# Phase 3 start-up: earlier work on tiles 0 to 2 among the weight jobs, a separate first-tile schedule on each engine, and a new unit order for the first tile

A Trainium2 kernel in raw Bass, reviewed for correctness before it was run.

## The reference

~~~python
import numpy as np
import jax
import jax.numpy as jnp
def _softmax(x, axis=-1):
    return jax.nn.softmax(x, axis=axis)
def _gelu(x):
    return jax.nn.gelu(x, approximate=True)
def _silu(x):
    return jax.nn.silu(x)
def _sigmoid(x):
    return jax.nn.sigmoid(x)
def _layernorm(x, axis=-1, eps=1e-05):
    m = jnp.mean(x, axis=axis, keepdims=True)
    v = jnp.var(x, axis=axis, keepdims=True)
    return (x - m) / jnp.sqrt(v + eps)
def _scatter_add(tgt, idx, src, axis=0):
    return tgt.at[idx].add(src)
def _segment_sum(src, seg, n):
    return jax.ops.segment_sum(src, seg, n)
kernel_name = 'mk_seq_preln_d1_jaxref_r2_9c740d'
def setup_inputs(seed: int=0):
    np.random.seed(seed)
    _w = jnp.asarray
    def _L0_attn_setup():
        import jax, jax.numpy as jnp
        import numpy as np
        D_MODEL, N_HEADS = (512, 16)
        D_H = D_MODEL // N_HEADS
        D_HR = D_H // 2
        D_LATENT = 128
        THETA = 10000.0
        def rope(x, theta=THETA):
            S, d = (x.shape[-2], x.shape[-1])
            inv = theta ** (-jnp.arange(0, d, 2, dtype=jnp.float32) / d)
            ang = jnp.arange(S, dtype=jnp.float32)[:, None] * inv
            cos, sin = (jnp.cos(ang), jnp.sin(ang))
            x1, x2 = (x[..., 0::2], x[..., 1::2])
            r1 = x1 * cos - x2 * sin
            r2 = x1 * sin + x2 * cos
            return jnp.stack([r1, r2], axis=-1).reshape(x.shape)
        key = jax.random.key(seed)
        ks = jax.random.split(key, 9)
        s = lambda fan_in: 1.0 / np.sqrt(fan_in)
        return {'x': jax.random.normal(ks[0], (4, 1024, D_MODEL), jnp.float32), 'W_DQ': jax.random.normal(ks[1], (D_MODEL, D_LATENT), jnp.float32) * s(D_MODEL), 'W_UQ': jax.random.normal(ks[2], (D_LATENT, N_HEADS * D_H), jnp.float32) * s(D_LATENT), 'W_QR': jax.random.normal(ks[3], (D_LATENT, N_HEADS * D_HR), jnp.float32) * s(D_LATENT), 'W_DKV': jax.random.normal(ks[4], (D_MODEL, D_LATENT), jnp.float32) * s(D_MODEL), 'W_UK': jax.random.normal(ks[5], (D_LATENT, N_HEADS * D_H), jnp.float32) * s(D_LATENT), 'W_UV': jax.random.normal(ks[6], (D_LATENT, N_HEADS * D_H), jnp.float32) * s(D_LATENT), 'W_KR': jax.random.normal(ks[7], (D_MODEL, D_HR), jnp.float32) * s(D_MODEL), 'W_O': jax.random.normal(ks[8], (N_HEADS * D_H, D_MODEL), jnp.float32) * s(N_HEADS * D_H)}
    _L0_attn_in = _L0_attn_setup()
    def _L0_ffn_setup():
        import jax, jax.numpy as jnp
        import numpy as np
        BLOCK = 16
        _GRID = jnp.array([0.0, 0.5, 1.0, 1.5, 2.0, 3.0, 4.0, 6.0], dtype=jnp.float32)
        _MID = jnp.array([0.25, 0.75, 1.25, 1.75, 2.5, 3.5, 5.0], dtype=jnp.float32)
        def fp4_quant_dequant(x):
            shape = x.shape
            xb = x.reshape(shape[:-1] + (shape[-1] // BLOCK, BLOCK))
            scale = jnp.max(jnp.abs(xb), axis=-1, keepdims=True) / 6.0
            scale = jnp.maximum(scale, jnp.float32(1e-12))
            xn = xb / scale
            idx = jnp.searchsorted(_MID, jnp.abs(xn))
            q = _GRID[idx] * jnp.sign(xn) * scale
            return q.reshape(shape)
        def fp4_linear(x, w):
            xq = fp4_quant_dequant(x)
            wq = fp4_quant_dequant(w)
            return jnp.einsum('bsk,nk->bsn', xq, wq)
        key = jax.random.key(seed)
        k1, k2, k3, k4 = jax.random.split(key, 4)
        H, I = (512, 1408)
        x = jax.random.normal(k1, (4, 2048, H), dtype=jnp.float32)
        w_gate = jax.random.normal(k2, (I, H), dtype=jnp.float32) * 0.02
        w_up = jax.random.normal(k3, (I, H), dtype=jnp.float32) * 0.02
        w_down = jax.random.normal(k4, (H, I), dtype=jnp.float32) * 0.02
        return {'x': x, 'w_gate': w_gate, 'w_up': w_up, 'w_down': w_down}
    _L0_ffn_in = _L0_ffn_setup()
    _d = {'L0_attn_x': _L0_attn_in['x'], 'L0_attn_W_DQ': _L0_attn_in['W_DQ'], 'L0_attn_W_UQ': _L0_attn_in['W_UQ'], 'L0_attn_W_QR': _L0_attn_in['W_QR'], 'L0_attn_W_DKV': _L0_attn_in['W_DKV'], 'L0_attn_W_UK': _L0_attn_in['W_UK'], 'L0_attn_W_UV': _L0_attn_in['W_UV'], 'L0_attn_W_KR': _L0_attn_in['W_KR'], 'L0_attn_W_O': _L0_attn_in['W_O'], 'L0_ffn_w_gate': _L0_ffn_in['w_gate'], 'L0_ffn_w_up': _L0_ffn_in['w_up'], 'L0_ffn_w_down': _L0_ffn_in['w_down']}
    _x0 = _d['L0_attn_x']
    _d['L0_attn_x'] = jax.random.normal(jax.random.fold_in(jax.random.key(seed), 1), (8, 1024, 512), dtype=_x0.dtype)
    del _x0
    return _d
def reference(L0_attn_x, L0_attn_W_DQ, L0_attn_W_UQ, L0_attn_W_QR, L0_attn_W_DKV, L0_attn_W_UK, L0_attn_W_UV, L0_attn_W_KR, L0_attn_W_O, L0_ffn_w_gate, L0_ffn_w_up, L0_ffn_w_down):
    def _L0_attn_ref(x, W_DQ, W_UQ, W_QR, W_DKV, W_UK, W_UV, W_KR, W_O):
        import jax, jax.numpy as jnp
        import numpy as np
        D_MODEL, N_HEADS = (512, 16)
        D_H = D_MODEL // N_HEADS
        D_HR = D_H // 2
        D_LATENT = 128
        THETA = 10000.0
        def rope(x, theta=THETA):
            S, d = (x.shape[-2], x.shape[-1])
            inv = theta ** (-jnp.arange(0, d, 2, dtype=jnp.float32) / d)
            ang = jnp.arange(S, dtype=jnp.float32)[:, None] * inv
            cos, sin = (jnp.cos(ang), jnp.sin(ang))
            x1, x2 = (x[..., 0::2], x[..., 1::2])
            r1 = x1 * cos - x2 * sin
            r2 = x1 * sin + x2 * cos
            return jnp.stack([r1, r2], axis=-1).reshape(x.shape)
        B, S, _ = x.shape
        d_qk = D_H + D_HR
        c_q = x @ W_DQ
        Qc = (c_q @ W_UQ).reshape(B, S, N_HEADS, D_H).transpose(0, 2, 1, 3)
        Qr = (c_q @ W_QR).reshape(B, S, N_HEADS, D_HR).transpose(0, 2, 1, 3)
        Qr = rope(Qr)
        c_kv = x @ W_DKV
        Kc = (c_kv @ W_UK).reshape(B, S, N_HEADS, D_H).transpose(0, 2, 1, 3)
        Kr = rope((x @ W_KR)[:, None, :, :])
        Kr = jnp.broadcast_to(Kr, (B, N_HEADS, S, D_HR))
        V = (c_kv @ W_UV).reshape(B, S, N_HEADS, D_H).transpose(0, 2, 1, 3)
        Q = jnp.concatenate([Qc, Qr], axis=-1)
        K = jnp.concatenate([Kc, Kr], axis=-1)
        scores = jnp.einsum('bhqd,bhkd->bhqk', Q, K)
        scores = jnp.clip(scores, -80.0, 80.0)
        causal = jnp.tril(jnp.ones((S, S), dtype=bool))
        scores = jnp.where(causal, scores, -jnp.inf)
        weights = jax.nn.softmax(scores / jnp.sqrt(jnp.float32(d_qk)), axis=-1)
        attn = jnp.einsum('bhqk,bhkd->bhqd', weights, V)
        attn = attn.transpose(0, 2, 1, 3).reshape(B, S, N_HEADS * D_H)
        return attn @ W_O
    def _L0_ffn_ref(x, w_gate, w_up, w_down):
        import jax, jax.numpy as jnp
        import numpy as np
        BLOCK = 16
        _GRID = jnp.array([0.0, 0.5, 1.0, 1.5, 2.0, 3.0, 4.0, 6.0], dtype=jnp.float32)
        _MID = jnp.array([0.25, 0.75, 1.25, 1.75, 2.5, 3.5, 5.0], dtype=jnp.float32)
        def fp4_quant_dequant(x):
            shape = x.shape
            xb = x.reshape(shape[:-1] + (shape[-1] // BLOCK, BLOCK))
            scale = jnp.max(jnp.abs(xb), axis=-1, keepdims=True) / 6.0
            scale = jnp.maximum(scale, jnp.float32(1e-12))
            xn = xb / scale
            idx = jnp.searchsorted(_MID, jnp.abs(xn))
            q = _GRID[idx] * jnp.sign(xn) * scale
            return q.reshape(shape)
        def fp4_linear(x, w):
            xq = fp4_quant_dequant(x)
            wq = fp4_quant_dequant(w)
            return jnp.einsum('bsk,nk->bsn', xq, wq)
        gate = fp4_linear(x, w_gate)
        y = fp4_linear(x, w_up)
        h = jax.nn.silu(gate) * y
        return fp4_linear(h, w_down)
    x = L0_attn_x
    x = x + _L0_attn_ref(_layernorm(x, axis=-1), L0_attn_W_DQ, L0_attn_W_UQ, L0_attn_W_QR, L0_attn_W_DKV, L0_attn_W_UK, L0_attn_W_UV, L0_attn_W_KR, L0_attn_W_O)
    x = x + _L0_ffn_ref(_layernorm(x, axis=-1), L0_ffn_w_gate, L0_ffn_w_up, L0_ffn_w_down)
    return x
_drawn_inputs = setup_inputs
def setup_inputs(seed=0):
    import zlib
    import numpy as np
    out = dict(_drawn_inputs(seed))
    spreads = {}
    factors = {}
    for name, (base, spread) in spreads.items():
        noise = np.random.default_rng([zlib.crc32(name.encode()), seed]).standard_normal(out[name].shape)
        drawn = base * np.exp(spread * noise) if base else spread * noise
        out[name] = jnp.asarray(drawn.astype(out[name].dtype))
    for name, factor in factors.items():
        out[name] = (out[name] * factor).astype(out[name].dtype)
    return out
~~~

## The kernel before

This version passed the check below.

Parts that the change does not touch are left out, as marked.

~~~python
from contextlib import ExitStack
import numpy as np
import concourse.bass as bass
from concourse import mybir
F32 = mybir.dt.float32
F32R = mybir.dt.float32r
I32 = mybir.dt.int32
U8 = mybir.dt.uint8
ALU = mybir.AluOpType
ACT = mybir.ActivationFunctionType
AX_X = mybir.AxisListType.X
P = 128
BANK = 512
S = 1024
D = 512
HEADS, DH, DR = 16, 32, 16
LAT = 128
DC = D // P
NI = 4
GROUPS = HEADS // NI
F = 1408
FC = F // P
QB = 16
LN_EPS = 1e-5
CLIP = 80.0
SCALE = 1.0 / float(np.sqrt(np.float32(DH + DR)))
P_MAX = float(np.exp(CLIP * SCALE))
P_MIN = float(np.exp(-CLIP * SCALE))
def rope_tables():
# ... lines 30 to 33 left out
    turn = np.tile(np.concatenate([-sin, sin]), (P // DR, 1))
    planes = [np.tile(-sin, (reps, 1)), np.tile(cos, (reps, 1)), np.tile(sin, (reps, 1)), turn]
# ... lines 36 to 38 left out
MAGIC = float(2 ** 22)
TIES = float(1.0 - 2.0 ** -23)
MIN_SCALE = float(np.float32(1e-12))
SIXTH = float(np.float32(1.0) / np.float32(6.0))
EXPONENT, TOP_MANTISSA = 0x7F800000, 0x00400000
SCALES_STEPS, ROUND_STEPS = 4, 3
# ... lines 45 to 56 left out
CODE_ZERO = 64.0
CODE_STEP = float(2 ** 23)
CODES = 4
CONSTANT_BYTES = float(np.frombuffer(bytes([64] * CODES), np.float32)[0])
# ... lines 61 to 80 left out
FREED_BY_ACT = ["K0", "K1", "Q0", "Q1", "V0", "V1"]
FREED_BY_DVE = ["C0", "C1", "KR", "X0", "X1", "R"]
STORES1 = 14 * 16
class Front:
    def __init__(self, nc, ctx, t):
        def sb(name, shape, dt=F32):
            return ctx.enter_context(nc.sbuf_tensor("sb_" + name, shape, dt, side="right"))
        def sem(name):
            return ctx.enter_context(nc.semaphore(name))
# ... lines 90 to 95 left out
        WP = t["w_all"].shape[-1]
# ... lines 97 to 133 left out
def projections(nc, t, B, front):
    with ExitStack() as ctx:
        def sb(name, shape, dt=F32):
            return ctx.enter_context(nc.sbuf_tensor("sb_" + name, shape, dt))
        def sem(name):
            return ctx.enter_context(nc.semaphore(name))
        O_LAT, O_KR, O_UQ, O_UK, O_UV, O_QR = 0, 1024, 1536, 2048, 2560, 3072
        NW = O_QR + 256
        ring = [ctx.enter_context(nc.psum_tensor(f"p1_ring{i}", [P, 2, BANK], F32)) for i in range(RING1)]
# ... lines 143 to 167 left out
        WP = t["w_all"].shape[-1]
# ... lines 169 to 205 left out
        def freed(eng, n, name):
            if name in FREED_BY_ACT:
                eng.wait_ge(act_free, (n + 1) * len(FREED_BY_ACT) + (FREED_BY_ACT.index(name) + 1))
            else:
                eng.wait_ge(dve_free, (n + 1) * len(FREED_BY_DVE) + (FREED_BY_DVE.index(name) + 1))
        def freed_last(eng, n, name):
            names = [u for u in FREED_BY_DVE if u[0] != "X"]
            eng.wait_ge(dve_free, (n + 1) * len(FREED_BY_DVE) + (names.index(name) + 1))
        def slot(units, u):
            return (2 + units.index(u)) % RING1
# ... lines 216 to 294 left out
        def _(pool):
            pool.memset(mhalf[:], -0.5).then_inc(s_rstd, 1)
            pool.sem_inc(rope_lo, 2)
            pool.wait_ge(s_rstd, 1)
            def inverse_deviation(m):
                pool.wait_ge(s_stat, m * 10 + 10)
                if not (isinstance(m, int) and m == 0):
# ... lines 302 to 328 left out
        def _(act):
            def normalise(m, u):
                act.wait_ge(s_rstd, m * 2 + 3)
                for s in range(2):
# ... lines 333 to 339 left out
            act.copy(w_hi[:, 0:O_KR], w_raw[:, 0:O_KR]).then_inc(s_whi, 1)
            def round_x(u, number, ring_slot):
                act.wait_ge(ps_ready, number + 1)
                src = ring[ring_slot][:].rearrange("p s (c q) -> p s c q", c=DC)
# ... lines 344 to 385 left out
        def _(dve):
# ... lines 387 to 390 left out
            def row_stats(m):
# ... lines 392 to 403 left out
                dve.tensor_scalar(vareps[:], moments[:, :, 1], LN_EPS, None, ALU.add).then_inc(s_stat, 1)
            def rest_of_x(u, where, hi_count, free_count):
                dve.wait_ge(act_hi, hi_count)
                src = ring[where][:].rearrange("p s (c q) -> p s c q", c=DC)
# ... lines 408 to 553 left out
PROBS = 6
HALF = S // BANK
STEPS = [(half, j, max(0, P * (j - 4 * half))) for half in range(HALF) for j in range(4 * half + 4)]
NS = len(STEPS)
LOADS2 = 4 * 16
SUMS = [(4, 5), (6, 7)]
TOTAL_STEP = NS - 1
WARM_UP = 32
TOTAL = "total"
DENOMS = [0, 1, 2, 3, 8, 9, 10, 11, TOTAL]
DENOMS_AT = {3: [0], 4: [1], 5: [2], 6: [3], 9: [8], 11: [9]}
DENOMS_NEXT = [10, 11, TOTAL]
DENOMS_HALF = 4
DENOM_STEP = 6
LATE_SLOTS = 4
FIRST_LATE = 28
LATE = {28: 7, 29: 8, 30: 9, 31: 10, 32: 2, 33: 1}
# ... lines 571 to 574 left out
CHUNK = 2 * NI * S // P
class Ahead:
    def __init__(self, nc, ctx, t):
        def sb(name, shape, dt=F32):
            return ctx.enter_context(nc.sbuf_tensor("sb_" + name, shape, dt))
        def sem(name):
            return ctx.enter_context(nc.semaphore(name))
# ... lines 582 to 594 left out
        self.ps_od = ctx.enter_context(nc.psum_tensor("ps_od", [P, 2, BANK], F32))
# ... lines 596 to 614 left out
        self.jobs += [(2, r, a, b - a) for r in range(DC) for a, b in SLICES]
    def load_tile(self, sp, b, j):
        i = j % 2
        b, j = (b + 1, j - TILES) if j >= TILES else (b, j)
        sp.dma_start(self.at_in[:, i], self.at_v[b, j]).then_inc(self.in_loaded[i], 16)
    def load_x(self, sp, b, j):
        i = j % 2
        b, j = (b + 1, j - TILES) if j >= TILES else (b, j)
        sp.dma_start(self.x1[:, j % 4, :], self.x_v[b, j]).then_inc(self.x_loaded[i], 16)
    def load_inverse(self, sp, b, j):
        b, j = (b + 1, j - TILES) if j >= TILES else (b, j)
        for i in range(NI):
            sp.dma_start(self.inv_in[i * DH:(i + 1) * DH],
                         self.inv_v[b, j, i].unsqueeze(0).to_broadcast([DH, GROUPS, P])).then_inc(self.inv_loaded, 16)
    def divide_tile(self, pool, i, inverses, loads):
        pool.wait_ge(self.in_loaded[i], loads)
        pool.wait_ge(self.inv_loaded, inverses)
        at = self.at_in[:, i]
        pool.tensor_tensor(at, at, self.inv_in[:], ALU.mult).then_inc(self.at_divided, 1)
    def load_chunk(self, sp, a):
        sp.dma_start(self.chunk[:], self.dn[a]).then_inc(self.chunk_loaded, 16)
    def invert_chunk(self, dve):
        dve.reciprocal(self.chunk[:], self.chunk[:]).then_inc(self.chunk_inverted, 1)
    def store_chunk(self, sp, a):
# ... lines 639 to 642 left out
def attention(nc, t, B, front, ahead):
    with ExitStack() as ctx:
        def sb(name, shape, dt=F32):
            return ctx.enter_context(nc.sbuf_tensor("sb_" + name, shape, dt))
        def sem(name):
            return ctx.enter_context(nc.semaphore(name))
        scores = [ctx.enter_context(nc.psum_tensor(f"scores{i}", [P, 2, BANK], F32)) for i in range(RING2)]
# ... lines 650 to 664 left out
        WP = t["w_all"].shape[-1]
# ... lines 666 to 695 left out
        def groups(eng, body):
# ... lines 697 to 703 left out
            body(G2 - 1, 1, False, True)
        def following(it2, s):
            return (it2, 1) if s == 0 else (it2 + 1, 0)
        def preceding(it2, s):
# ... lines 708 to 720 left out
        def _(sp):
# ... lines 722 to 751 left out
            def body(it2, s, first, last):
# ... lines 753 to 764 left out
                if last:
# ... lines 766 to 773 left out
                    for n in range(PREP_SLOTS):
                        ahead.load_job(sp, n, ahead.stage[:, n])
                    sp.wait_ge(ahead.at_divided, 1)
                    ahead.load_inverse(sp, 0, 1)
                store(it2, s, 0)
# ... lines 779 to 787 left out
            groups(sp, body)
            sp.wait_ge(w_stored, 16 * (G2 + 1))
            for h in range(HALF):
                sp.wait_ge(at_stored[h], 16 * (2 * G2 + 1 - h))
                sp.wait_ge(d_stored[h], 16 * (2 * G2 + 1 - h))
            sp.wait_ge(ahead.chunk_stored, 16 * (G2 + 1))
        @block.gpsimd
        def _(pool):
            ahead.divide_tile(pool, 0, 16 * NI, 16)
        @block.scalar
        def _(act):
# ... lines 799 to 831 left out
            def copy_denominators(it2, s, half):
                act.wait_ge(denoms_done, denom_no(it2, s, len(DENOMS) if half else DENOMS_HALF))
                act.wait_ge(d_stored[1 - half], it2 * 32 + (s * 16 + 16 + 16 * half))
                act.copy(d_sb[:], ps_d).then_inc(d_free, 1)
# ... lines 836 to 842 left out
            def body(it2, s, first, last):
                for k in range(NS):
# ... lines 845 to 866 left out
                    if last and k == 9:
                        act.wait_ge(ahead.at_divided, 1)
                        act.copy(ahead.at_hi[:], ahead.at_in[:, 0]).then_inc(ahead.at_rounded, 1)
            groups(act, body)
        @block.vector
        def _(dve):
# ... lines 873 to 913 left out
            def body(it2, s, first, last):
# ... lines 915 to 918 left out
                for k in range(NS):
# ... lines 920 to 967 left out
                    elif k == 9:
                        add_sums(it2, s, 0)
                        if s == 1 and not (isinstance(it2, int) and it2 == 0):
                            dve.wait_ge(ahead.chunk_loaded, it2 * 16)
                            ahead.invert_chunk(dve)
                    elif k == 10:
# ... lines 974 to 987 left out
        def _(pe):
# ... lines 989 to 1038 left out
            def body(it2, s, first, last):
                for k in range(NS):
                    if k + 1 < NS:
                        score(it2, s, k + 1)
                    elif not last:
                        score(*following(it2, s), 0)
                    if k > 0:
                        weigh(it2, s, k - 1)
                    elif not first:
                        weigh(*preceding(it2, s), NS - 1)
                        for x in DENOMS_NEXT:
                            denominators(*preceding(it2, s), x)
                    for x in DENOMS_AT.get(k, ()):
                        denominators(it2, s, x)
            groups(pe, body)
            weigh(G2 - 1, 1, NS - 1)
            for x in DENOMS_NEXT:
                denominators(G2 - 1, 1, x)
RING3 = 4
UNITS3 = ["WO", "HT0", "G0", "HT1", "G1", "G2", "XT", "DN"]
UNITS3_BEFORE = ["WO", "XT"]
UNITS3_FIRST = [u for u in UNITS3 if u not in ("HT0", "HT1", "DN")]
UNITS3_LAST = [u for u in UNITS3 if u not in ("WO", "XT")]
UNITS3_AFTER = ["HT0", "HT1", "DN"]
TILES = S // P
UNROLL3 = 4
PREP_SLOTS = 7
GATE_JOBS = 2 * FC
SLICES = [(0, 512), (512, 1024), (1024, F)]
HT_CHUNKS = [(0, 8), (8, FC)]
X_STEPS = SCALES_STEPS + 1 + ROUND_STEPS
def feed_forward(nc, t, B, ahead):
    with ExitStack() as ctx:
        def sb(name, shape, dt=F32):
            return ctx.enter_context(nc.sbuf_tensor("sb_" + name, shape, dt))
        def sem(name):
            return ctx.enter_context(nc.semaphore(name))
        ring = [ctx.enter_context(nc.psum_tensor(f"p3_ring{i}", [P, 2, BANK], F32)) for i in range(RING3 - 1)]
# ... lines 1077 to 1091 left out
        rest_q = room[:, 0:3 * P].rearrange("p (c q) -> p c q", q=P)
        rest_spread = room[:, 3 * P:6 * P].rearrange("p (c q) -> p c q", q=P)
        h_codes = [room[:, 6 * P:7 * P], room[:, 7 * P:8 * P],
                   stage[:].rearrange("p a b -> p (a b)")[:, F:F + P]]
        h_values = sb("h_values", [P, 2 * CODES, P])
        h_spread = [*(sb(f"h_spread{s}", [P, P])[:] for s in range(2)), rest_spread]
        x_values = x_big[:].rearrange("p (c q) -> p c q", q=P)
        x_codes = sb("x_codes", [P, P])
        x_spread = sb("x_spread", [P, P])
        x_turned = sb("x_scale_turned", [P, P // CODES])
        h_turned = sb("h_scale_turned", [P, 3, P // CODES])
        code_zero = sb("code_zero", [P, 1])
        ht_hi, ht_lo = (sb(f"ht_{x}", [P, FC, P], F32R) for x in ("hi", "lo"))
        stats = sb("stats3", [P, 6])
        moments = sb("moments3", [P, 2])
        vareps = sb("vareps3", [P, 1])
        rstd = sb("rstd3", [P, 1])
        shift = sb("shift3", [P, 1])
        negmean = sb("negmean3", [P, 1])
        minus = sb("minus_one", [P, 1])
        mhalf = sb("mhalf3", [P, 1])
        amax, x_scale, x_inv = (sb(f"x_{n}", [P, D // QB]) for n in ("amax", "scale", "inv"))
        all_weighed = PROBS + B * GROUPS * NS
        all_denoms = B * GROUPS * len(DENOMS)
        h_inv = sb("h_inv", [P, F // QB])
        h_scale = sb("h_scale", [P, 3 * (P // CODES)])
# ... lines 1118 to 1148 left out
        stored = [sem(f"out_stored{i}") for i in range(4)]
        def flags(q, r):
            return (isinstance(q, int) and q * UNROLL3 + r == 0,
                    isinstance(q, int) and q * UNROLL3 + r == tiles - 1)
        def exists(q, r):
            return not isinstance(q, int) or 0 <= q * UNROLL3 + r < tiles
        def place(q, r, name):
# ... lines 1156 to 1208 left out
        def _(sp):
            def store(b, j):
                q, r = b * HALF + j // UNROLL3, j % UNROLL3
                sp.wait_ge(ps_free, number(q, r + 1, "DN") + RING3 + 1)
                sp.sem_inc(result_seen, 1)
                b, j = (b - 1, j + TILES) if j < 0 else (b, j)
# ... lines 1215 to 1231 left out
                else:
                    for c in range(3):
                        blocks = h_sc[s, c * P // QB:(c + 1) * P // QB]
                        sp.dma_start(h_spread[s][:, c, :], blocks.unsqueeze(1).to_broadcast([P // QB, QB, P])
                                     ).then_inc(h_spread_loaded[1], 16)
            sp.wait_ge(ahead.s_wo_lo, GROUPS)
            ahead.load_x(sp, 0, 0)
            for n in range(PREP_SLOTS, len(jobs)):
                earlier = [m for m in range(n) if slot_of(m) == slot_of(n)]
                if earlier:
                    sp.wait_ge(turned, earlier[-1] + 1)
                ahead.load_job(sp, n, slot(n))
                if n == 18:
                    store_x_scale(0, 0)
                if n == 20:
                    spread_x_scale(0, 0)
                if n == 11:
                    sp.wait_ge(o_copied, 1)
                    sp.dma_start(t["at"][B * GROUPS - 1, :, BANK:S], last_o[:]).then_inc(last_stored, 16)
                    sp.wait_ge(d_copied, 1)
                    sp.dma_start(last_dn, last_d[0:P:DH, :]).then_inc(last_stored, 16)
            sp.wait_ge(ps_free, number(0, -1, "WO") + RING3 + 1)
            sp.wait_ge(last_stored, 32)
            ahead.load_chunk(sp, 2 * B - 1)
            ahead.load_x(sp, 0, 1)
            ahead.load_tile(sp, 0, 2)
            sp.wait_ge(ahead.at_divided, 2)
            ahead.load_inverse(sp, 0, 2)
            def body(b, j):
                q, r = b * HALF + j // UNROLL3, j % UNROLL3
                if exists(q, r + 2):
                    sp.wait_ge(stored[(r + 2) % 4], count(q, (r + 2) // 4 * 4, 4, 16))
                    ahead.load_x(sp, b, j + 2)
                if exists(q, r + 3):
                    sp.wait_ge(ps_free, number(q, r, "WO") + RING3 + 1)
                    ahead.load_tile(sp, b, j + 3)
                if exists(q, r + 1):
                    store_x_scale(q, r + 1)
                    spread_x_scale(q, r + 1)
                for s in range(2):
                    spread_h_scale(q, r, s)
                if exists(q, r + 3):
                    sp.wait_ge(ahead.at_divided, count(q, r, 1, 3))
                    ahead.load_inverse(sp, b, j + 3)
                spread_h_scale(q, r, 2)
                if exists(q, r - 1):
                    store(b, j - 1)
                if isinstance(b, int) and (b, j) == (0, 1):
# ... lines 1280 to 1296 left out
        def _(pool):
            pool.memset(mhalf[:], -0.5).then_inc(s_rstd, 1)
            pool.memset(minus[:], -1.0).then_inc(constants, 1)
            pool.wait_ge(s_rstd, 1)
            pool.wait_ge(constants, 1)
            pool.memset(code_zero[:], CODE_ZERO).then_inc(constants, 1)
            pool.memset(h_scale[:, F // QB:], 1.0).then_inc(constants, 1)
            for i in range(4):
                pool.sem_inc(stored[i], 16)
            def divide(q, r):
                ahead.divide_tile(pool, r % 2, count(q, r, 16 * NI, 16 * NI), count(q, r // 2 * 2, 8, 16))
            def rest_of_attention(q, r):
                pool.wait_ge(at_rounded, count(q, r, 1, 1))
                pool.tensor_tensor(at_lo[:], at_in[:, r % 2], at_hi[:].bitcast(F32), ALU.subtract).then_inc(at_rest, 1)
            def inverse_deviation(q, r):
                pool.wait_ge(ln_steps, count(q, r, 3, 2))
                pool.tensor_tensor(negmean[:], moments[:, 0:1], minus[:], ALU.mult).then_inc(s_rstd, 1)
                pool.wait_ge(ln_steps, count(q, r, 3, 3))
                pool.tensor_tensor(rstd[:], vareps[:], mhalf[:], ALU.pow).then_inc(s_rstd, 1)
                own(pool, s_rstd, count(q, r, 3, 3))
                pool.tensor_tensor(shift[:], negmean[:], rstd[:], ALU.mult).then_inc(s_rstd, 1)
            def hidden_y(q, r, s):
                a, b = SLICES[s]
                x = blocks_of(h[:, a:b])
                pool.wait_ge(h_scaled, count(q, r, 3 * SCALES_STEPS, (s + 1) * SCALES_STEPS))
                pool.tensor_tensor(x, x, spread(h_inv[:, a // QB:b // QB], (b - a) // QB), ALU.mult).then_inc(h_y, 1)
            divide(0, 1)
            inverse_deviation(0, 0)
            rest_of_attention(0, 1)
            def body(q, r):
                if exists(q, r + 1):
                    inverse_deviation(q, r + 1)
                hidden_y(q, r, 0)
                if exists(q, r + 2):
                    divide(q, r + 2)
                if flags(q, r)[0]:
                    pool.wait_ge(ps_ready, number(q, r, "G1") + 1)
                    pool.memset(h_codes[2], CONSTANT_BYTES).then_inc(constants, 1)
                hidden_y(q, r, 1)
                hidden_y(q, r, 2)
                if exists(q, r + 2):
                    rest_of_attention(q, r + 2)
            iterations(pool, body)
        @block.scalar
        def _(act):
            def round_attention(q, r):
                act.wait_ge(ahead.at_divided, count(q, r, 1, 1))
                if exists(q, r - 1):
                    act.wait_ge(ps_ready, number(q, r - 2, "WO") + 1)
                act.copy(at_hi[:], at_in[:, r % 2]).then_inc(at_rounded, 1)
            def normalise(q, r):
                act.wait_ge(s_rstd, count(q, r, 3, 4))
                act.activation(xq[:], x1[:, r % 4, :], ACT.Identity, bias=shift[:], scale=rstd[:]).then_inc(x_normed, 1)
            def magic_x(q, r):
                act.wait_ge(x_chain, count(q, r, X_STEPS, SCALES_STEPS + 1))
                if exists(q, r - 1):
                    act.wait_ge(x_rest, count(q, r, 1))
                act.mul(x_big[:], xq[:], MAGIC).then_inc(x_magic, 1)
            def magic_h(q, r, s):
                a, b = SLICES[s]
                act.wait_ge(h_y, count(q, r, 3, s + 1))
                if not (flags(q, r)[0] and s < 2):
                    act.wait_ge(h_round, count(q, r, 3 * ROUND_STEPS, (s - 1) * ROUND_STEPS))
                act.mul(h_big[:, h_slot(r, s), 0:b - a], h[:, a:b], MAGIC).then_inc(h_magic, 1)
            def silu_of(q, r, s):
                a, b = SLICES[s]
                act.wait_ge(ps_ready, number(q, r, f"G{s}") + 1)
                act.activation(h[:, a:b], ring[where(q, r, f"G{s}")][:, 0, 0:b - a], ACT.Silu).then_inc(silu_done, 1)
            def code_x(q, r):
                act.wait_ge(x_chain, count(q, r, X_STEPS, X_STEPS))
                act.activation(x_codes[:].bitcast(U8), xq[:], ACT.Identity, bias=code_zero[:],
                               scale=CODE_STEP).then_inc(x_coded, 1)
            def code_hidden(q, r, s):
                a, b = SLICES[s]
                act.wait_ge(h_round, count(q, r, 3 * ROUND_STEPS, (s + 1) * ROUND_STEPS))
                if s < 2:
                    out, codes = h_codes[s].bitcast(U8), h[:, a:b]
                else:
                    out = bytes_of(h_codes[s])[:, 0:(b - a) // P]
                    codes = h[:, a:b].rearrange("p (c q) -> p c q", q=P)
                act.activation(out, codes, ACT.Identity, bias=code_zero[:], scale=CODE_STEP).then_inc(h_coded, 1)
            def round_x(q, r, it):
                act.wait_ge(ps_free, number(*it, "XT") + RING3 + 1)
                act.copy(xt_hi[:], x_values).then_inc(x_hi, 1)
            def round_hidden(q, r, j):
                a, b = HT_CHUNKS[j]
                act.wait_ge(ps_free, number(q, r, f"HT{j}") + RING3 + 1)
                act.copy(ht_hi[:, a:b], values(j)).then_inc(ht_rounded, 1)
            def round_job(n):
                act.wait_ge(turned, n + 1)
                act.copy(split_at(n)[0], job_out(n)).then_inc(hi, 1)
            act.wait_ge(constants, 3)
            act.wait_ge(ahead.pv_done, all_weighed)
            act.wait_ge(ahead.denoms_done, all_denoms)
            act.copy(last_d[:], ring[3][:, 1]).then_inc(d_copied, 1)
            for n in range(GATE_JOBS):
                round_job(n)
                if n == 0:
                    act.copy(last_o[:], ring[3][:, 0]).then_inc(o_copied, 1)
                if n == 5:
                    round_attention(0, 1)
                if n == 8:
                    act.wait_ge(last_stored, 32)
                    normalise(0, 0)
                if n == 11:
                    magic_x(0, 0)
                if n == 14:
                    code_x(0, 0)
                if n == 20:
                    round_x(0, 0, (0, -1))
            def body(q, r):
                first = flags(q, r)[0]
                following = exists(q, r + 1)
                if following:
                    normalise(q, r + 1)
                if exists(q, r - 1):
                    round_hidden(q, r, 0)
                if first:
                    for n in range(GATE_JOBS, 25):
                        round_job(n)
                if following:
                    magic_x(q, r + 1)
                if first:
                    for n in range(25, FIRST_LATE):
                        round_job(n)
                silu_of(q, r, 0)
                if exists(q, r - 1):
                    round_hidden(q, r, 1)
                if first:
                    for n in range(FIRST_LATE, len(jobs)):
                        round_job(n)
                        if n == 30:
                            code_x(q, r + 1)
                magic_h(q, r, 0)
                if following and not first:
                    code_x(q, r + 1)
                silu_of(q, r, 1)
                code_hidden(q, r, 0)
                if exists(q, r + 2):
                    round_attention(q, r + 2)
                silu_of(q, r, 2)
                magic_h(q, r, 1)
                if following:
                    round_x(q, r + 1, (q, r))
                magic_h(q, r, 2)
                code_hidden(q, r, 1)
                if first:
                    act.wait_ge(constants, 4)
                code_hidden(q, r, 2)
            iterations(act, body)
            for j in range(2):
                round_hidden(bodies - 1, UNROLL3, j)
        @block.vector
        def _(dve):
            dve.sem_inc(ps_free, RING3)
            def read_out(q, r, name):
                dve.wait_ge(ps_ready, number(q, r, name) + 1)
                return ring[where(q, r, name)]
            def residual(q, r, it):
                ps = read_out(*it, "WO")
                dve.wait_ge(ahead.x_loaded[r % 2], count(q, r // 2 * 2, 8, 16))
                x = x1[:, r % 4, :]
                dve.tensor_tensor(x, ps[:, 0, :], x, ALU.add).then_inc(ps_free, 1)
                own(dve, ps_free, number(*it, "WO") + RING3 + 1)
                dve.bn_stats(stats[:], x).then_inc(ln_steps, 1)
                own(dve, ln_steps, count(q, r, 3, 1))
# ... lines 1463 to 1465 left out
                dve.tensor_scalar(vareps[:], moments[:, 1:2], LN_EPS, None, ALU.add).then_inc(ln_steps, 1)
            def x_to_y(q, r):
                n = count(q, r, X_STEPS)
                dve.wait_ge(x_normed, count(q, r, 1, 1))
# ... lines 1470 to 1473 left out
                dve.tensor_tensor(x, x, spread(x_inv[:], D // QB), ALU.mult).then_inc(x_chain, 1)
            def x_to_q(q, r):
                n = count(q, r, X_STEPS, 1 + SCALES_STEPS)
                dve.wait_ge(x_magic, count(q, r, 1, 1))
# ... lines 1478 to 1481 left out
            def shared(scales):
                return scales.unsqueeze(1).to_broadcast([P, CODES, P])
            def decode_x(q, r, it):
                dve.wait_ge(x_spread_loaded, count(q, r, 16, 16))
                words = read_out(*it, "XT")[:, 0, 0:P]
                decode(x_values, words, shared(x_spread[:])).then_inc(ps_free, 1)
            def hidden(q, r, s):
                a, b = SLICES[s]
                ps = ring[where(q, r, f"G{s}")]
                dve.wait_ge(silu_done, count(q, r, 3, s + 1))
                dve.tensor_tensor(h[:, a:b], ps[:, 1, 0:b - a], h[:, a:b], ALU.mult).then_inc(ps_free, 1)
                own(dve, ps_free, number(q, r, f"G{s}") + RING3 + 1)
                n = slice(a // QB, b // QB)
                fp4_half_scales(dve, h[:, a:b], amax[:, 0:(b - a) // QB], h_scale[:, n], h_inv[:, n], h_scaled,
                                count(q, r, 3 * SCALES_STEPS, s * SCALES_STEPS))
                dve.transpose(h_turned[:, s], h_scale[:, s * P // CODES:(s + 1) * P // CODES]).then_inc(h_turned_done, 1)
            def round_hidden(q, r, s):
                a, b = SLICES[s]
                dve.wait_ge(h_magic, count(q, r, 3, s + 1))
                fp4_round(dve, h[:, a:b], h_big[:, h_slot(r, s), 0:b - a], h[:, a:b], h_round,
                          count(q, r, 3 * ROUND_STEPS, s * ROUND_STEPS))
            def decode_hidden(q, r, j):
# ... lines 1504 to 1509 left out
                else:
                    i = decode(rest_q, ps[:, 0, 0:P], h_spread[2])
                i.then_inc(ps_free, 1)
            def rest_of_x(q, r):
                dve.wait_ge(x_hi, count(q, r, 1, 1))
                dve.tensor_tensor(xt_lo[:], x_values, xt_hi[:].bitcast(F32), ALU.subtract).then_inc(x_rest, 1)
# ... lines 1516 to 1519 left out
            def result(q, r):
                ps = read_out(q, r + 1, "DN")
                x = x1[:, r % 4, :]
                dve.tensor_tensor(x, ps[:, 0, :], x, ALU.add).then_inc(ps_free, 1)
            def rest_of_job(n):
                d_hi, d_lo = split_at(n)
                dve.wait_ge(hi, n + 1)
                dve.tensor_tensor(d_lo, job_out(n), d_hi.bitcast(F32), ALU.subtract).then_inc(lo, 1)
            dve.wait_ge(constants, 3)
            dve.tensor_tensor(at_lo[:], at_in[:, 0], at_hi[:].bitcast(F32), ALU.subtract).then_inc(at_rest, 1)
            for n in range(GATE_JOBS):
                rest_of_job(n)
                if n == 3:
                    residual(0, 0, (0, -1))
                if n == 8:
                    x_to_y(0, 0)
                if n == 12:
                    x_to_q(0, 0)
                if n == 19:
                    decode_x(0, 0, (0, -1))
            rest_of_x(0, 0)
            def body(q, r):
                following = exists(q, r + 1)
                first = flags(q, r)[0]
                if following:
                    residual(q, r + 1, (q, r))
                if exists(q, r - 1):
                    decode_hidden(q, r, 0)
                if first:
                    for n in range(GATE_JOBS, 24):
                        rest_of_job(n)
                if following:
                    x_to_y(q, r + 1)
                if exists(q, r - 1):
                    rest_of_hidden(q, r - 1, 0)
                if first:
                    for n in range(24, FIRST_LATE):
                        rest_of_job(n)
                hidden(q, r, 0)
                if exists(q, r - 1):
                    decode_hidden(q, r, 1)
                if first:
                    for n in range(FIRST_LATE, 30):
                        rest_of_job(n)
                if following:
                    x_to_q(q, r + 1)
                if first:
                    for n in range(30, len(jobs)):
                        rest_of_job(n)
                round_hidden(q, r, 0)
                if exists(q, r - 1):
                    rest_of_hidden(q, r - 1, 1)
                hidden(q, r, 1)
                hidden(q, r, 2)
                if following:
                    decode_x(q, r + 1, (q, r))
                round_hidden(q, r, 1)
                if following:
                    rest_of_x(q, r + 1)
                round_hidden(q, r, 2)
                if exists(q, r - 1):
                    result(q, r - 1)
                if first:
                    dve.wait_ge(ahead.chunk_loaded, 16 * 2 * B)
                    ahead.invert_chunk(dve)
            iterations(dve, body)
            for j in range(2):
                decode_hidden(bodies - 1, UNROLL3, j)
                rest_of_hidden(bodies - 1, 3, j)
            result(bodies - 1, 3)
        @block.tensor
        def _(pe):
            def start(q, r, name):
                pe.wait_ge(ps_free, number(q, r, name) + 1)
                return ring[where(q, r, name)]
            PASSES = ((0, 0), (0, 1), (1, 0))
            def project(q, r, it):
                ps = start(*it, "WO")
                pe.wait_ge(at_rest, count(q, r, 1, 1))
                at, wo = (at_hi, at_lo), (wo_hi, wo_lo)
# ... lines 1600 to 1604 left out
            def gate_up(q, r, s):
# ... lines 1606 to 1609 left out
                if flags(q, r)[0] and s == 2:
                    pe.wait_ge(lo, len(jobs))
                xt, wg = (xt_hi, xt_lo), (wg_hi, wg_lo)
                for c in range(DC):
# ... lines 1614 to 1620 left out
                i.then_inc(ps_ready, 1)
            def turn_x(q, r, it):
                ps = start(*it, "XT")
                pe.wait_ge(x_coded, count(q, r, 1, 1))
# ... lines 1625 to 1640 left out
            def turn_weights(n):
                w = jobs[n][3]
                pe.wait_ge(ahead.loads[slot_of(n)], 16 * (used_in(n) + 1))
                if n >= GATE_JOBS:
                    pe.wait_ge(lo, max(GATE_JOBS, n - 1))
                elif n >= RING3:
                    pe.wait_ge(lo, n - RING3 + 1)
                elif n == RING3 - 1:
                    pe.wait_ge(d_copied, 1)
                for c in range(w // P):
                    features = slice(c, w, CODES) if w == D else slice(c * P, (c + 1) * P)
                    i = pe.transpose(job_bank(n)[:, c * P:(c + 1) * P], slot(n)[:, features], ident[:])
                i.then_inc(turned, 1)
            pe.wait_ge(ahead.s_id, 16)
            pe.wait_ge(ahead.s_wo_lo, GROUPS)
            for n in range(GATE_JOBS):
                turn_weights(n)
                if n == 3:
                    project(0, 0, (0, -1))
                if n == 16:
                    turn_x(0, 0, (0, -1))
            pe.wait_ge(lo, GATE_JOBS)
            def body(q, r):
                following = exists(q, r + 1)
                if following:
                    project(q, r + 1, (q, r))
                for s in range(3):
                    if s < 2 and exists(q, r - 1):
                        turn_hidden(q, r, s)
                    gate_up(q, r, s)
                if following:
                    turn_x(q, r + 1, (q, r))
                if exists(q, r - 1):
                    down(q, r - 1)
            iterations(pe, body)
            for j in range(2):
                turn_hidden(bodies - 1, UNROLL3, j)
            down(bodies - 1, 3)
def latent_attention_block(nc, x, w_dq, w_uq, w_qr, w_dkv, w_uk, w_uv, w_kr, w_o, w_all, ident, rope, out):
    B = x.shape[0]
    def scratch(name, shape):
        return nc.dram_tensor(name, shape, F32, kind="Internal").ap()
    t = dict(x=x, W_DQ=w_dq, W_UQ=w_uq, W_QR=w_qr, W_DKV=w_dkv, W_UK=w_uk, W_UV=w_uv, W_KR=w_kr, W_O=w_o,
# ... lines 1684 to 1696 left out
_INS = ["L0_attn_x", "L0_attn_W_DQ", "L0_attn_W_UQ", "L0_attn_W_QR", "L0_attn_W_DKV", "L0_attn_W_UK",
        "L0_attn_W_UV", "L0_attn_W_KR", "L0_attn_W_O"]
_FFN = ["L0_ffn_w_gate", "L0_ffn_w_up", "L0_ffn_w_down"]
def kernel(**inputs):
# ... lines 1701 to 1711 left out
    args = [nc.dram_tensor(name, a.shape, _mybir.dt.from_np(a.dtype), kind="ExternalInput").ap()
            for name, a in arrays.items()]
    out = nc.dram_tensor("out_0_dram", inputs["L0_attn_x"].shape, F32, kind="ExternalOutput").ap()
# ... lines 1715 to 1718 left out
~~~

## The change

The change shortens the start of the feed-forward phase. Tile 0's layer norm, quantisation and turn move earlier among the 22 gate and up weight jobs. Tile 1's projection, layer norm and first quantisation steps, and tile 2's division and rounding, move in front of the loop. The first trip gets its own `first_tile` order on the scalar and vector engines, with tile 1's turn (`XT`) placed before tile 0's last gate slice (`G2`). A one-column Silu runs early to load the activation table before it is needed.

~~~diff
--- before.py
+++ after.py
@@ -1056,9 +1056,9 @@
                 denominators(G2 - 1, 1, x)
 RING3 = 4
 UNITS3 = ["WO", "HT0", "G0", "HT1", "G1", "G2", "XT", "DN"]
 UNITS3_BEFORE = ["WO", "XT"]
-UNITS3_FIRST = [u for u in UNITS3 if u not in ("HT0", "HT1", "DN")]
+UNITS3_FIRST = ["WO", "G0", "G1", "XT", "G2"]
 UNITS3_LAST = [u for u in UNITS3 if u not in ("WO", "XT")]
 UNITS3_AFTER = ["HT0", "HT1", "DN"]
 TILES = S // P
 UNROLL3 = 4
@@ -1100,8 +1100,9 @@
         x_spread = sb("x_spread", [P, P])
         x_turned = sb("x_scale_turned", [P, P // CODES])
         h_turned = sb("h_scale_turned", [P, 3, P // CODES])
         code_zero = sb("code_zero", [P, 1])
+        silu_ready = sb("silu_ready", [P, 1])
         ht_hi, ht_lo = (sb(f"ht_{x}", [P, FC, P], F32R) for x in ("hi", "lo"))
         stats = sb("stats3", [P, 6])
         moments = sb("moments3", [P, 2])
         vareps = sb("vareps3", [P, 1])
@@ -1240,24 +1241,26 @@
                 earlier = [m for m in range(n) if slot_of(m) == slot_of(n)]
                 if earlier:
                     sp.wait_ge(turned, earlier[-1] + 1)
                 ahead.load_job(sp, n, slot(n))
-                if n == 18:
+                if n == 14:
+                    ahead.load_x(sp, 0, 1)
+                if n == 15:
                     store_x_scale(0, 0)
-                if n == 20:
+                if n == 17:
                     spread_x_scale(0, 0)
-                if n == 11:
+                if n == 23:
+                    sp.wait_ge(ps_free, number(0, -1, "WO") + RING3 + 1)
+                    ahead.load_tile(sp, 0, 2)
+                    sp.wait_ge(ahead.at_divided, 2)
+                    ahead.load_inverse(sp, 0, 2)
+                if n == 8:
                     sp.wait_ge(o_copied, 1)
                     sp.dma_start(t["at"][B * GROUPS - 1, :, BANK:S], last_o[:]).then_inc(last_stored, 16)
                     sp.wait_ge(d_copied, 1)
                     sp.dma_start(last_dn, last_d[0:P:DH, :]).then_inc(last_stored, 16)
-            sp.wait_ge(ps_free, number(0, -1, "WO") + RING3 + 1)
             sp.wait_ge(last_stored, 32)
             ahead.load_chunk(sp, 2 * B - 1)
-            ahead.load_x(sp, 0, 1)
-            ahead.load_tile(sp, 0, 2)
-            sp.wait_ge(ahead.at_divided, 2)
-            ahead.load_inverse(sp, 0, 2)
             def body(b, j):
                 q, r = b * HALF + j // UNROLL3, j % UNROLL3
                 if exists(q, r + 2):
                     sp.wait_ge(stored[(r + 2) % 4], count(q, (r + 2) // 4 * 4, 4, 16))
@@ -1322,20 +1325,24 @@
                 pool.tensor_tensor(x, x, spread(h_inv[:, a // QB:b // QB], (b - a) // QB), ALU.mult).then_inc(h_y, 1)
             divide(0, 1)
             inverse_deviation(0, 0)
             rest_of_attention(0, 1)
+            inverse_deviation(0, 1)
+            divide(0, 2)
+            rest_of_attention(0, 2)
             def body(q, r):
-                if exists(q, r + 1):
+                first = flags(q, r)[0]
+                if exists(q, r + 1) and not first:
                     inverse_deviation(q, r + 1)
                 hidden_y(q, r, 0)
-                if exists(q, r + 2):
+                if exists(q, r + 2) and not first:
                     divide(q, r + 2)
-                if flags(q, r)[0]:
+                if first:
                     pool.wait_ge(ps_ready, number(q, r, "G1") + 1)
                     pool.memset(h_codes[2], CONSTANT_BYTES).then_inc(constants, 1)
                 hidden_y(q, r, 1)
                 hidden_y(q, r, 2)
-                if exists(q, r + 2):
+                if exists(q, r + 2) and not first:
                     rest_of_attention(q, r + 2)
             iterations(pool, body)
         @block.scalar
         def _(act):
@@ -1392,44 +1399,62 @@
             for n in range(GATE_JOBS):
                 round_job(n)
                 if n == 0:
                     act.copy(last_o[:], ring[3][:, 0]).then_inc(o_copied, 1)
+                if n == 3:
+                    act.activation(silu_ready[:], code_zero[:], ACT.Silu)
                 if n == 5:
                     round_attention(0, 1)
-                if n == 8:
+                if n == 6:
                     act.wait_ge(last_stored, 32)
                     normalise(0, 0)
-                if n == 11:
+                if n == 8:
                     magic_x(0, 0)
-                if n == 14:
+                if n == 10:
                     code_x(0, 0)
+                if n == 12:
+                    round_x(0, 0, (0, -1))
+                if n == 18:
+                    normalise(0, 1)
                 if n == 20:
-                    round_x(0, 0, (0, -1))
+                    round_attention(0, 2)
+            def first_tile():
+                for n in range(GATE_JOBS, FIRST_LATE):
+                    round_job(n)
+                    if n == 22:
+                        magic_x(0, 1)
+                    if n == 26:
+                        code_x(0, 1)
+                silu_of(0, 0, 0)
+                for n in range(FIRST_LATE, len(jobs)):
+                    round_job(n)
+                    if n == 30:
+                        magic_h(0, 0, 0)
+                silu_of(0, 0, 1)
+                code_hidden(0, 0, 0)
+                round_x(0, 1, (0, 0))
+                magic_h(0, 0, 1)
+                silu_of(0, 0, 2)
+                code_hidden(0, 0, 1)
+                magic_h(0, 0, 2)
+                act.wait_ge(constants, 4)
+                code_hidden(0, 0, 2)
             def body(q, r):
-                first = flags(q, r)[0]
                 following = exists(q, r + 1)
+                if flags(q, r)[0]:
+                    first_tile()
+                    return
                 if following:
                     normalise(q, r + 1)
                 if exists(q, r - 1):
                     round_hidden(q, r, 0)
-                if first:
-                    for n in range(GATE_JOBS, 25):
-                        round_job(n)
                 if following:
                     magic_x(q, r + 1)
-                if first:
-                    for n in range(25, FIRST_LATE):
-                        round_job(n)
                 silu_of(q, r, 0)
                 if exists(q, r - 1):
                     round_hidden(q, r, 1)
-                if first:
-                    for n in range(FIRST_LATE, len(jobs)):
-                        round_job(n)
-                        if n == 30:
-                            code_x(q, r + 1)
                 magic_h(q, r, 0)
-                if following and not first:
+                if following:
                     code_x(q, r + 1)
                 silu_of(q, r, 1)
                 code_hidden(q, r, 0)
                 if exists(q, r + 2):
@@ -1439,10 +1464,8 @@
                 if following:
                     round_x(q, r + 1, (q, r))
                 magic_h(q, r, 2)
                 code_hidden(q, r, 1)
-                if first:
-                    act.wait_ge(constants, 4)
                 code_hidden(q, r, 2)
             iterations(act, body)
             for j in range(2):
                 round_hidden(bodies - 1, UNROLL3, j)
@@ -1528,45 +1551,58 @@
             dve.wait_ge(constants, 3)
             dve.tensor_tensor(at_lo[:], at_in[:, 0], at_hi[:].bitcast(F32), ALU.subtract).then_inc(at_rest, 1)
             for n in range(GATE_JOBS):
                 rest_of_job(n)
-                if n == 3:
+                if n == 2:
                     residual(0, 0, (0, -1))
+                if n == 6:
+                    x_to_y(0, 0)
                 if n == 8:
-                    x_to_y(0, 0)
+                    x_to_q(0, 0)
+                if n == 11:
+                    decode_x(0, 0, (0, -1))
                 if n == 12:
-                    x_to_q(0, 0)
-                if n == 19:
-                    decode_x(0, 0, (0, -1))
-            rest_of_x(0, 0)
+                    rest_of_x(0, 0)
+                if n == 14:
+                    residual(0, 1, (0, 0))
+                if n == 20:
+                    x_to_y(0, 1)
+            def first_tile():
+                for n in range(GATE_JOBS, FIRST_LATE):
+                    rest_of_job(n)
+                    if n == 24:
+                        x_to_q(0, 1)
+                hidden(0, 0, 0)
+                for n in range(FIRST_LATE, len(jobs)):
+                    rest_of_job(n)
+                    if n == 31:
+                        round_hidden(0, 0, 0)
+                hidden(0, 0, 1)
+                decode_x(0, 1, (0, 0))
+                rest_of_x(0, 1)
+                round_hidden(0, 0, 1)
+                hidden(0, 0, 2)
+                round_hidden(0, 0, 2)
+                dve.wait_ge(ahead.chunk_loaded, 16 * 2 * B)
+                ahead.invert_chunk(dve)
             def body(q, r):
                 following = exists(q, r + 1)
-                first = flags(q, r)[0]
+                if flags(q, r)[0]:
+                    first_tile()
+                    return
                 if following:
                     residual(q, r + 1, (q, r))
                 if exists(q, r - 1):
                     decode_hidden(q, r, 0)
-                if first:
-                    for n in range(GATE_JOBS, 24):
-                        rest_of_job(n)
                 if following:
                     x_to_y(q, r + 1)
                 if exists(q, r - 1):
                     rest_of_hidden(q, r - 1, 0)
-                if first:
-                    for n in range(24, FIRST_LATE):
-                        rest_of_job(n)
                 hidden(q, r, 0)
                 if exists(q, r - 1):
                     decode_hidden(q, r, 1)
-                if first:
-                    for n in range(FIRST_LATE, 30):
-                        rest_of_job(n)
                 if following:
                     x_to_q(q, r + 1)
-                if first:
-                    for n in range(30, len(jobs)):
-                        rest_of_job(n)
                 round_hidden(q, r, 0)
                 if exists(q, r - 1):
                     rest_of_hidden(q, r - 1, 1)
                 hidden(q, r, 1)
@@ -1578,11 +1614,8 @@
                     rest_of_x(q, r + 1)
                 round_hidden(q, r, 2)
                 if exists(q, r - 1):
                     result(q, r - 1)
-                if first:
-                    dve.wait_ge(ahead.chunk_loaded, 16 * 2 * B)
-                    ahead.invert_chunk(dve)
             iterations(dve, body)
             for j in range(2):
                 decode_hidden(bodies - 1, UNROLL3, j)
                 rest_of_hidden(bodies - 1, 3, j)
@@ -1654,22 +1687,27 @@
             pe.wait_ge(ahead.s_id, 16)
             pe.wait_ge(ahead.s_wo_lo, GROUPS)
             for n in range(GATE_JOBS):
                 turn_weights(n)
-                if n == 3:
+                if n == 2:
                     project(0, 0, (0, -1))
-                if n == 16:
+                if n == 11:
                     turn_x(0, 0, (0, -1))
+                if n == 14:
+                    project(0, 1, (0, 0))
             pe.wait_ge(lo, GATE_JOBS)
             def body(q, r):
                 following = exists(q, r + 1)
-                if following:
+                first = flags(q, r)[0]
+                if following and not first:
                     project(q, r + 1, (q, r))
                 for s in range(3):
                     if s < 2 and exists(q, r - 1):
                         turn_hidden(q, r, s)
+                    if first and s == 2:
+                        turn_x(q, r + 1, (q, r))
                     gate_up(q, r, s)
-                if following:
+                if following and not first:
                     turn_x(q, r + 1, (q, r))
                 if exists(q, r - 1):
                     down(q, r - 1)
             iterations(pe, body)
~~~

## The check

The check is the build for the chip, then a run in the instruction-level simulator with its race detector on. The run must end, and the outputs must be finite and agree with the reference within bounds. The ways it can end:

A. it passes
B. a data race: two accesses to the same memory (SBUF, PSUM or DRAM) that nothing orders, a PSUM bank conflict among them
C. a semaphore race: a wait that different increments can meet, or an increment or clear that is not ordered with a wait and can change what the wait sees
D. deadlock or hang: instructions wait on each other for ever, whether the build finds the cycle, the simulator stops, or the run times out
E. NaN or inf turns up in an output or on the way
F. wrong values: finite, but they differ from the reference by more than the check allows
G. a read of memory that was never written or still holds another tile's data, or an access out of bounds
H. the build refuses the kernel: no space, an operand or instruction that the hardware rules do not allow, or a check of the builder such as low-precision accumulation
I. the chip stops the program with an error

## The review, before the run

**Unit numbering.** `UNITS3_FIRST` is now WO, G0, G1, XT, G2. With the two units before it, the numbers are WO(0)=0, XT(0)=1, WO(1)=2, G0=3, G1=4, XT(1)=5, G2=6.
- PE issues `project(0,0)`, `turn_x(0,0)`, `project(0,1)`, G0, G1, `turn_x(0,1)`, G2, which matches.
- DVE frees in the same order: residual, decode_x, residual, hidden 0, hidden 1, decode_x, hidden 2. The `ps_free` and `ps_ready` counts agree.

**Deadlock, start-up jobs.** No cycle found.
- ACT at n=6 waits for `last_stored` 32. SP issues those stores at n=8, which needs `turned` 2, and `d_copied` 1 and `o_copied` 1, which ACT raises by its n=0.
- DVE at n=11 waits for the x scale spread that SP issues at n=17. Loading job 17 needs `turned` 11. With `lo` at 12, PE can turn through job 15.
- ACT at n=20 waits for `at_divided` 3, hence for SP's tile load at n=23, which needs `turned` 17. PE reaches that without ACT passing job 20.
- `project(0,1)` at n=14 needs `at_rest` 2, which follows ACT's n=5 and the pool.

**Buffers that move earlier.** These are safe.
- `rstd` and `shift`: DVE's `residual(0,1)` follows `x_to_y(0,0)`, which waits for `x_normed` 1. The pool therefore cannot overwrite them under `normalise(0,0)`.
- `at_hi` and `at_lo` for tile 2: `round_attention(0,2)` waits for `ps_ready` 3, so `project(0,1)` has finished reading.
- `at_in[:, 0]`: its reload waits for `ps_free` 5, after tile 0's readers.
- `x_turned` and `x_spread`: `decode_x(0,0)` waits for the spread before DVE rewrites the scales.

**`xt_hi` and `xt_lo`: not safe.** Each is a single buffer. `round_x` does `act.copy(xt_hi[:], x_values)`, and `gate_up` reads the same tensors through `xt, wg = (xt_hi, xt_lo), (wg_hi, wg_lo)`. The only wait before the write is `act.wait_ge(ps_free, number(*it, "XT") + RING3 + 1)`.

In the old order, PE turned XT after G2. A freed XT therefore implied that G2 had finished reading the old tile. The new body runs `turn_x(q, r + 1, (q, r))` before `gate_up(q, r, 2)`.

For tile 1 the wait is `ps_free` ≥ 5+4+1 = 10. That says units 0 to 5 are free and says nothing about G2, which is unit 6. In `first_tile`, ACT runs `round_x(0, 1, (0, 0))` before `silu_of(0, 0, 2)`, the first ACT instruction that waits for G2. DVE likewise runs `rest_of_x(0, 1)`, which writes `xt_lo[:]`, before `hidden(0, 0, 2)`; it waits only for `x_hi`.

PE starts G2 only after `lo` reaches 34. By then DVE has only `hidden(0,0,1)` and one decode left before ACT may overwrite `xt_hi`. The Trainium skill's "Trainium Architecture — The Big Picture" says engines run in parallel and synchronise only through semaphores. No semaphore connects G2's reads to these writes. If the writes land early, columns 1024 to 1407 of tile 0 mix tile 1's x.

**Late weight jobs' PSUM banks.** `job_bank` is not shown. `if flags(q, r)[0] and s == 2: pe.wait_ge(lo, len(jobs))` looks like the guard for a unit that reuses those banks. Unit 5 was G2 and is now XT, which runs before that wait. If those banks are unit 5's slot, `turn_x(0,1)` may write over an unread job.

**`magic_h(0,0,0)` after job 30.** It now precedes jobs 31 to 33. It is safe only if `h_big`'s first slot does not hold job 31's weights. The layout is not shown.

**Numerics and legality.** The arithmetic is unchanged. `silu_ready` is a `[P, 1]` tile that nobody reads, and its input `code_zero` is covered by `constants` 3.

**Least trusted place:** `round_x(0, 1, ...)` and `rest_of_x(0, 1)` against `gate_up(0, 0, 2)`.

Chances: A 8, B 80, C 2, D 3, E 0, F 4, G 1, H 2, I 0.

Forecast: B

## The result

The version failed with a data race.

~~~text
RaceCondition: Single-core race (core 0)
WRITE(sb_xq_hi) without proper synchronization with prior op READ(sb_xq_hi) which is PE instruction #12114, but this WRITE is only synchronized with PE instructions through #12110.
Prior Instruction I-9689 :  PE Matmult out=[dt.float32@p3_ring2_set+512:[[1024, 128], [1, 384]]] in=[dt.float32r@sb_wg_lo_set+6656:[[11264, 128], [1, 384]], dt.float32r@sb_xq_hi_set:[[512, 128], [1, 128]]] start_tensor_calc=False stop_tensor_calc=False tile_size=(128, 128) tile_position=(0, 0) 
Current Instruction I-7351 : ACT TensorCopy wait:S[p3_ps_free]>=10 out=[dt.float32r@sb_xq_hi_set:[[512, 128], [1, 512]]] in=[dt.float32@sb_x_big_set:[[512, 128], [1, 512]]]  update:S[x_hi]++1
~~~

## The repair

A later version passed the same check. Against the failing version:

~~~diff
--- before.py
+++ after.py
@@ -1425,21 +1425,21 @@
                     if n == 26:
                         code_x(0, 1)
                 silu_of(0, 0, 0)
                 for n in range(FIRST_LATE, len(jobs)):
                     round_job(n)
                     if n == 30:
                         magic_h(0, 0, 0)
                 silu_of(0, 0, 1)
                 code_hidden(0, 0, 0)
-                round_x(0, 1, (0, 0))
                 magic_h(0, 0, 1)
                 silu_of(0, 0, 2)
+                round_x(0, 1, (0, 0))
                 code_hidden(0, 0, 1)
                 magic_h(0, 0, 2)
                 act.wait_ge(constants, 4)
                 code_hidden(0, 0, 2)
             def body(q, r):
                 following = exists(q, r + 1)
                 if flags(q, r)[0]:
                     first_tile()
                     return
@@ -1572,21 +1572,21 @@
                     if n == 24:
                         x_to_q(0, 1)
                 hidden(0, 0, 0)
                 for n in range(FIRST_LATE, len(jobs)):
                     rest_of_job(n)
                     if n == 31:
                         round_hidden(0, 0, 0)
                 hidden(0, 0, 1)
                 decode_x(0, 1, (0, 0))
-                rest_of_x(0, 1)
                 round_hidden(0, 0, 1)
                 hidden(0, 0, 2)
+                rest_of_x(0, 1)
                 round_hidden(0, 0, 2)
                 dve.wait_ge(ahead.chunk_loaded, 16 * 2 * B)
                 ahead.invert_chunk(dve)
             def body(q, r):
                 following = exists(q, r + 1)
                 if flags(q, r)[0]:
                     first_tile()
                     return
                 if following:
~~~

## Which parts matter

Each of these was run through the same check:

- only the part of the repair at lines 1434 to 1437 (from `round_x(0, 1, (0, 0))`) of the failing version: passed the check
- only the part of the repair at lines 1581 to 1584 (from `rest_of_x(0, 1)`) of the failing version: failed with a data race, as before

## Why

**The fault.** The tensor that the tool calls `sb_xq_hi` is the single buffer `xt_hi`. The flagged write copies `sb_x_big` into it and increments `x_hi`, which is `act.copy(xt_hi[:], x_values).then_inc(x_hi, 1)` in `round_x`. Every gate slice of a tile reads that buffer through `xt, wg = (xt_hi, xt_lo), (wg_hi, wg_lo)`.

The guard on the write is `act.wait_ge(ps_free, number(*it, "XT") + RING3 + 1)`. It is a statement about PSUM units, and it protected `xt_hi` because G2 came before XT in the unit order. In the old body the turn came after all three gate slices, so a freed XT implied that G2's reads of `xt_hi` were done.

The change puts `turn_x(q, r + 1, (q, r))` in front of `gate_up(q, r, 2)` on the first trip, and `UNITS3_FIRST` becomes `["WO", "G0", "G1", "XT", "G2"]`. Tile 0's WO and XT are units 0 and 1. The units of the first trip's list are WO 2, G0 3, G1 4, XT 5, G2 6. For `round_x(0, 1, (0, 0))` the wait is 5+4+1 = 10, the value printed in the message.

DVE gives `RING3` = 4 at the start and one per freed unit, so the count reaches ten at `decode_x(0, 1, (0, 0))`. Nothing in that chain includes unit 6.

**The reported pair.** The matmul writes 384 columns, and 1408−1024 = 384 is the width of slice 2 only. It writes ring 2, which fits unit 6 modulo 4. The write is ordered with PE only through #12110, and the read is #12114. That fits #12110 as the end of the XT turn and #12114 as an early matmul of G2. The bodies of `turn_x` and `gate_up` are left out, so those instruction positions are an inference.

On ACT, `silu_of(0, 0, 2)`, the first wait for G2, stood after `round_x`.

**The repair.** On ACT, `round_x(0, 1, (0, 0))` moves behind `silu_of(0, 0, 2)`. That call waits for `ps_ready` at G2's number + 1 = 7, which `i.then_inc(ps_ready, 1)` gives at the end of `gate_up`. ACT has therefore seen the last read of tile 0's `xt_hi` and `xt_lo` before it overwrites the first of them. This is a cure, because a real semaphore now stands between read and write.

The runs of the parts decide which half matters. The ACT half alone passed. The DVE half alone failed with a data race as before.

The code agrees. `rest_of_x` begins with `dve.wait_ge(x_hi, count(q, r, 1, 1))`, and `x_hi` is raised by `round_x`. Once `round_x` is behind G2, the write of `xt_lo` is too. In the failing version that write was as unordered as the first one, though the tool stopped at `xt_hi`.

Moving `rest_of_x(0, 1)` behind `hidden(0, 0, 2)` is not needed for correctness. By code order it lets DVE do `round_hidden(0, 0, 1)` and `hidden(0, 0, 2)` instead of standing at the `x_hi` wait. No timing is shown.

**Later trips.** The non-first body still has `turn_x` after the gate slices, so there the XT wait covers G2.

**Not settled.** The message shows missing order, not wrong bytes. Whether the write ever lands before a G2 read in time is not shown.

## On a chip

It could do harm. The Trainium skill's page "Trainium Architecture — The Big Picture" says that engines run in parallel, meet only through semaphores, and that unsynchronised access to the same memory is a real hazard. If ACT or DVE ran early, G2 would take tile 1's x in part or all of the sums for tile 0's columns 1024 to 1407, which would be finite wrong values, and the page names a hardware error for PSUM but not for SBUF; no chip run is shown, so how often the timing would allow it is open.

## The review in hindsight

The review named the fault and its letter. The deciding step was to ask what the unchanged wait still implied after the reorder: "That says units 0 to 5 are free and says nothing about G2, which is unit 6." Its value 10 is the one in the tool's message. It then checked ACT and DVE for any other wait on G2 before the writes and found the first ones, `silu_of(0, 0, 2)` and `hidden(0, 0, 2)`, too late.

Two further suspicions, the late jobs' PSUM banks and `magic_h(0,0,0)` after job 30, were left open because the layouts are not shown. The repair touches neither, and the repaired version passed, so neither fails this check.

It listed `round_x` and `rest_of_x` side by side. It noted that the second waits only for `x_hi`, but did not add that `round_x` raises it, so that moving `round_x` alone passes the check, as the run of that part shows.

## What to carry to other kernels

When instructions on one engine are reordered, list every wait elsewhere that relied on the old order, including waits whose own text did not change. A semaphore that counts freed PSUM units says that an SBUF buffer has been read only if the units counted include or follow that buffer's last read. For a single-buffered tile, name its last reader on each engine and find a wait on that reader's completion before each new write. If a second writer already waits for the first, check whether the order given to the first also covers the last read of the second's buffer.
